# A change to a kernel

A Trainium2 kernel in raw Bass. Each change is traced through the code before it is run; then its result is given, and at the end why.

## The inputs

From the reference program:

~~~python
kernel_name = 'mk_adj_resnorm_d1_adj_r2_fb9445'
_drawn_inputs = setup_inputs
def setup_inputs(seed: int=0):
    np.random.seed(seed)
    _w = jnp.asarray
    def _rec_inputs():
        import jax
        import jax.numpy as jnp
        _gk = jax.random.key(seed)
        x = -9.806e-05 + 1 * jax.random.normal(jax.random.fold_in(_gk, 1), (4096, 64), jnp.float32)
        _w = (1.0 + jnp.arange(4096, dtype=jnp.float32)) ** (-0.5)
        _w = _w / _w.mean()
        _pij = jnp.clip(0.000488281 * _w[:, None] * _w[None, :], 0.0, 1.0)
        _a = jax.random.uniform(jax.random.fold_in(_gk, 2), (4096, 4096)) < _pij
        adj = _a.astype(jnp.int32)
        return (x, adj)
    x, adj = _rec_inputs()
    def _L0_gnn_setup():
        import jax, jax.numpy as jnp
        import numpy as np
        ALPHA = 0.2
        NEG_BIG = -9000000000000000.0
        key = jax.random.key(seed)
        k1, k2, k3, k4, k5 = jax.random.split(key, 5)
        N, M, F_in, F_out = (4096, 4096, 64, 64)
        item_embs = jax.random.normal(k1, (N, F_in), dtype=jnp.float32)
        entity_embs = jax.random.normal(k2, (M, F_in), dtype=jnp.float32)
        adj = jax.random.randint(k3, (N, M), 0, 2, dtype=jnp.int32)
        W = jax.random.normal(k4, (F_in, F_out), dtype=jnp.float32)
        a = jax.random.normal(k5, (2 * F_out, 1), dtype=jnp.float32)
        return {'item_embs': item_embs, 'entity_embs': entity_embs, 'adj': adj, 'W': W, 'a': a}
    _L0_gnn_all = _L0_gnn_setup()
    _L0_gnn_in = {k: v for k, v in _L0_gnn_all.items() if k in ('entity_embs', 'W', 'a')}
    del _L0_gnn_all
    return {'x': x, 'adj': adj, 'L0_gnn_entity_embs': _L0_gnn_in['entity_embs'], 'L0_gnn_W': _L0_gnn_in['W'], 'L0_gnn_a': _L0_gnn_in['a']}
def setup_inputs(seed=0):
    import zlib
    import numpy as np
    out = dict(_drawn_inputs(seed))
    spreads = {}
    factors = {}
    for name, (base, spread) in spreads.items():
        noise = np.random.default_rng([zlib.crc32(name.encode()), seed]).standard_normal(out[name].shape)
        drawn = base * np.exp(spread * noise) if base else spread * noise
        out[name] = jnp.asarray(drawn.astype(out[name].dtype))
    for name, factor in factors.items():
        out[name] = (out[name] * factor).astype(out[name].dtype)
    return out
~~~

## The kernel

This version passes the check below. Parts that the changes do not touch are left out, as marked.

~~~python
import numpy as np
import concourse.bass as bass
from concourse import mybir
from contextlib import ExitStack
P = 128
N, M, F = 4096, 4096, 64
SIZES = (4, 8, 8, 8, 4)
T = max(SIZES)
NG = len(SIZES)
TILE0 = [sum(SIZES[:g]) for g in range(NG)]
NT = N // P
NB = M // P
STEPS = NG * NB
PAIRS = STEPS // 2
GROUP_PAIRS = NB // 2
CHUNK = 4
CHUNKS = STEPS // CHUNK
LATE = NB // CHUNK - 1
RAWS = 5
RING = 44
SLOTS = 5
XS = 4
LAG = 3
CODES = 32
SPAN = 128.0
FLOOR = 100.0
LIFT = 40.0
LN2 = 0.6931471805599453
Q = 32
QUADS = P // Q
ALPHA = 0.2
CLEAR = 120.0
EPS = 1e-5
HIST_LAG = 3
HIST_END = 22
ACC_AT = 2
TURN_SUMS_AT = 5
TURN_BACK_AT = 10
ELU_AT = 14
SQUARE_AT = 21
HIST_COPY_AT = 23
SPREAD_AT = 24
DECODE_AT = 27
ROW_AT = 27
DROW_AT = 28
FEATURES_AT = 11
NONE_AT = (27, 29)
RESCALE_AT = 30
NONE = 40
FINISH_AT = {7: 0, 13: 1, 17: 2, 18: 3, 19: 4, 20: 5, 24: 6, 25: 7}
ROWS = N // 512
CODES_AT = 7
def attention_layernorm(nc, x, adj, ent_blocks, turned_in, weights_in, out):
    fp32, bf16, i32 = mybir.dt.float32, mybir.dt.bfloat16, mybir.dt.int32
    ALU, ACT, AX = mybir.AluOpType, mybir.ActivationFunctionType, mybir.AxisListType
    def rows(a, g):
        part = a[P * TILE0[g]:P * (TILE0[g] + SIZES[g]), :]
        return part.rearrange("(p t) m -> p t m", p=P)
    ctx = ExitStack()
    with ctx:
        def sb(name, shape, dt):
            return ctx.enter_context(nc.sbuf_tensor(name, shape, dt))
        def ps(name, shape, dt):
            return ctx.enter_context(nc.psum_tensor(name, shape, dt))
        def sem(name):
            return ctx.enter_context(nc.semaphore(name))
        raw = sb("raw", [P, RAWS, T, P * CHUNK], bf16)
        mask = sb("mask", [P, RING, P * T], bf16)
        pb = sb("pb", [P, N], fp32)
        ent_sb = sb("ent_sb", [P, NB, F], fp32)
        x_sb = sb("x_sb", [P, NT, F], fp32)
        wts = sb("wts", [P, SLOTS, P * T], fp32)
        xm = sb("xm", [P, XS, P * T], bf16)
        drow = sb("drow", [P, 2, P * T], bf16)
        codes = sb("codes", [P, NB, CODES], bf16)
        ident = sb("ident", [P, P], bf16)
# ... lines 77 to 87 left out
        qcol = sb("qcol", [P, NB], fp32)
        qneg = sb("qneg", [P, NB], fp32)
        place = sb("place", [P, NB], fp32)
        q_bend = sb("q_bend", [P, NB], fp32)
        q_bias = sb("q_bias", [P, NB], fp32)
# ... lines 93 to 99 left out
        shift = sb("shift", [P, 1], fp32)
# ... lines 101 to 104 left out
        qmin_neg = sb("qmin_neg", [P, 1], fp32)
        qinv = sb("qinv", [P, 1], fp32)
        qstep = sb("qstep", [P, 1], fp32)
        qbase = sb("qbase", [P, 1], fp32)
        key_slope = sb("key_slope", [P, 2], fp32)
        key_base = sb("key_base", [P, 1], fp32)
        base_diff = sb("base_diff", [P, 1], fp32)
        p_base = sb("p_base", [P, NT], fp32)
        empty = sb("empty", [P, NT], fp32)
        st = sb("st", [P, 4, T], fp32)
        dcol = sb("dcol", [P, T], bf16)
        ent_part = sb("ent_part", [P, F], fp32)
        minus_one = sb("minus_one", [P, 1], fp32)
# ... lines 118 to 126 left out
        offs = wts[:, 2, 0:NB * CODES].rearrange("p (b k) -> p b k", k=CODES)
        a_rep = wts[0:F, 4, 0:2 * P].rearrange("f (k m) -> f k m", k=2)
        hist_sb = acc_sb
        x_wa1 = mask[:, RING - 8:RING - 4, :].rearrange("p s n -> p (s n)").bitcast(fp32).rearrange("p (t f) -> p t f", f=F)
        pairs = [ps(f"pairs{i}", [P, 2, P * T], bf16) for i in range(2)]
        acc = [ps(f"acc{i}", [P, 512], fp32) for i in range(2)]
        hist = ps("hist", [P, 512], fp32)
        misc = ps("misc", [P, 512], fp32)
        row_ps = misc[:, :].bitcast(bf16)
        w_in = sem("w_in")
        ent_in = sem("ent_in")
# ... lines 138 to 160 left out
        p_rows = sem("p_rows")
# ... lines 162 to 165 left out
        shift_step = sem("shift_step")
        bias_done = sem("bias_done")
        part_done = sem("part_done")
        none_done = sem("none_done")
        none_mm = sem("none_mm")
        pair_mm = sem("pair_mm")
        act_mask_done = sem("act_mask_done")
        dve_mask_done = sem("dve_mask_done")
        hist_mm = sem("hist_mm")
        hist_copied = sem("hist_copied")
        spread_mm = sem("spread_mm")
        st_step = sem("st_step")
# ... lines 178 to 180 left out
        x_done = sem("x_done")
        z_done = sem("z_done")
        w_done = sem("w_done")
# ... lines 184 to 199 left out
        block = ctx.enter_context(nc.Block())
        def cols(g):
            return P * SIZES[g]
        def half(g):
            return SIZES[g] // 2
        def fourth(g):
            return -(-SIZES[g] // QUADS)
        def fourths(g):
            return [(k, t, min(fourth(g), SIZES[g] - t)) for k, t in enumerate(range(0, SIZES[g], fourth(g)))]
        def features_at(g, t):
            at = P * (t % half(g)) + F * (t // half(g))
            return slice(at, at + F)
        def none_half(g):
            return e[:, :, :].rearrange("p t f -> p (t f)")[:, 0:P * half(g)]
        def made_by(s):
            if s < 0:
                return GROUP_PAIRS
            first = NB - (RING - NB)
            return min(PAIRS, (s + RING) // 2 if s >= first else GROUP_PAIRS + GROUP_PAIRS * s // first)
        def by_dve(j):
            g, k = divmod(j, GROUP_PAIRS)
            return g == 0 and k in (13, 15) or g == 1 and k % 2 == 1 or g == 2 and k in (1, 4, 8, 12)
        def by_act(j):
            return j == GROUP_PAIRS - 1 or not by_dve(j)
        def mask_made(engine, j):
            if by_act(j):
                engine.wait_ge(act_mask_done, sum(by_act(k) for k in range(j + 1)))
            if by_dve(j):
                engine.wait_ge(dve_mask_done, sum(by_dve(k) for k in range(j + 1)))
        @block.sync
        def _(sp):
            sp.dma_start(w_sb[:, :], weights_in).then_inc(w_in, 16)
            sp.dma_start(ent_sb[:, :, :], ent_blocks).then_inc(ent_in, 16)
            sp.wait_ge(ent_in, 16)
            for g in range(NG):
                sp.dma_start(x_sb[:, TILE0[g]:TILE0[g] + SIZES[g], :], rows(x, g)).then_inc(x_in, 16)
            for g in range(NG):
                if g < NG - 1:
                    sp.wait_ge(y_done, g + 1)
                else:
                    sp.wait_ge(last_done, 1)
                sp.dma_start(rows(out, g), y[:, 0:SIZES[g], :]).then_inc(out_done, 16)
            sp.wait_ge(out_done, 16 * NG)
        @block.gpsimd
        def _(pool):
            def load(n):
                g, c = divmod(n, NB // CHUNK)
                if n >= RAWS:
                    pool.wait_ge(pair_mm, (n - RAWS + 1) * CHUNK // 2)
                first = CHUNK // 2 if n == LATE else CHUNK
                pool.dma_start(raw[:, n % RAWS, 0:SIZES[g], 0:P * first],
                               rows(adj, g)[:, :, P * CHUNK * c:P * (CHUNK * c + first)]).then_inc(adj_in[n % RAWS], 16)
                if n == LATE:
                    pool.dma_start(raw[:, n % RAWS, 0:SIZES[g], P * first:P * CHUNK],
                                   rows(adj, g)[:, :, P * (CHUNK * c + first):P * CHUNK * (c + 1)]).then_inc(late_in, 16)
            def deviation(g):
                n = SIZES[g]
                pool.wait_ge(var_done, g + 1)
                pool.tensor_tensor(rstd[:, 0:n], var[:, 0:n], mhalf[:, 0:n], ALU.pow).then_inc(rstd_done, 1)
            load(0)
            pool.iota(steps_k[:, :], [[1, CODES]], base=0, channel_multiplier=0,
                      allow_small_or_imprecise_dtypes=True).then_inc(iota_done, 1)
            pool.memset(ident[:, :], 0.0).then_inc(ident_done, 1)
            pool.memset(identf[:, :], 0.0).then_inc(ident_done, 1)
            pool.wait_ge(ident_done, 2)
            pool.affine_select(out=identf[:, :], in_=identf[:, :], compare_op=ALU.not_equal, fill=1.0,
                               base=0, pattern=[[-1, P]], channel_multiplier=1).then_inc(ident_done, 1)
            pool.affine_select(out=ident[:, :], in_=ident[:, :], compare_op=ALU.not_equal, fill=1.0,
                               base=0, pattern=[[-1, P]], channel_multiplier=1).then_inc(ident_done, 1)
            for n in range(1, RAWS):
                load(n)
            deviations = 0
            for n in range(RAWS, CHUNKS):
                load(n)
                if n == (NB * (deviations + 1) + 28 + RING) // CHUNK + RAWS - 1:
                    deviation(deviations)
                    deviations += 1
            for g in range(deviations, NG):
                deviation(g)
        @block.scalar
        def _(act):
            act.wait_ge(const_done, 2)
            act.activation(rstd[:, :], mhalf[:, :], ACT.Exp)
            def p_row(c):
                act.wait_ge(p_mm, c + 1)
                act.activation(pb[:, 512 * c:512 * c + 512], acc[c % 2][:, :], ACT.Copy, scale=1 - ALPHA).then_inc(p_rows, 1)
            def store_pair(j):
                i = 2 * j
                if not by_act(j):
                    return
                act.wait_ge(pair_mm, j + 1)
                if i >= RING:
                    act.wait_ge(x_done, (i - RING) // 2 + 1)
                n = cols(i // NB)
                k = 1 if by_dve(j) else 2
                act.activation(mask[:, i % RING:i % RING + k, 0:n], pairs[j % 2][:, 0:k, 0:n], ACT.Relu,
                               scale=2.0 ** LIFT).then_inc(act_mask_done, 1)
            def copy_hist(g):
                n = P * half(g)
                act.wait_ge(hist_mm, GROUP_PAIRS * (g + 1))
                if g >= 2:
                    act.wait_ge(turn_back_mm, g - 1)
                act.activation(hist_sb[:, 0:n], hist[:, 0:n], ACT.Copy).then_inc(hist_copied, 1)
            def weights(g, b):
                i = NB * g + b
                part = wts[:, i % SLOTS, 0:cols(g)]
                act.wait_ge(z_done, i + 1)
                act.activation(part, part, ACT.Exp, bias=q_bias[:, b:b + 1]).then_inc(w_done, 1)
            def elu(g):
                n = SIZES[g]
                act.wait_ge(att_done, g + 1)
                act.activation(e[:, 0:n, :], y[:, 0:n, :], ACT.Exp).then_inc(elu_done, 1)
            def features(g):
                act.wait_ge(turn_back_mm, g + 1)
                act.wait_ge(sums_taken, g + 1)
                if g:
                    act.wait_ge(out_done, 16 * g)
                for t in range(SIZES[g]):
                    ins = act.activation(y[:, t, :], misc[:, features_at(g, t)], ACT.Copy, scale=total[:, t:t + 1])
                ins.then_inc(feats_taken, 1)
            def rescale(g):
                act.wait_ge(rstd_done, g + 1)
                for t in range(SIZES[g]):
                    ins = act.activation(y[:, t, :], y[:, t, :], ACT.Copy, scale=rstd[:, t:t + 1])
                ins.then_inc(y_done, 1)
            def none_rows(g, k):
                n = P * half(g)
                if k:
                    act.wait_ge(none_mm, 2 * g + 1)
                elif g:
                    act.wait_ge(var_done, g)
                act.activation(none_half(g), drow[:, g % 2, n * k:n * k + n], ACT.Relu, scale=2.0 ** (1 - NONE),
                               bias=minus_one[:, :]).then_inc(none_done, 1)
            def squares(g):
                n = SIZES[g]
                act.wait_ge(centred, g + 1)
                act.activation(e[:, 0:n, :], y[:, 0:n, :], ACT.Square).then_inc(square_done, 1)
            def take_row(g):
                act.wait_ge(row_mm, g + 1)
                if g >= 2:
                    act.wait_ge(x_done, GROUP_PAIRS * (g - 1))
                act.activation(drow[:, g % 2, 0:cols(g)], row_ps[:, 0:cols(g)], ACT.Copy).then_inc(drow_done, 1)
            def take_acc(g):
                act.wait_ge(w_used, NB * (g + 1))
                if g:
                    act.wait_ge(turn_back_mm, g)
                act.wait_ge(spread_mm, min(g + 2, NG))
                rows_of_sums = Q * len(fourths(g))
                features_taken = act.activation(acc_sb[:, 0:P * half(g)], acc[0][:, 0:P * half(g)], ACT.Copy)
                if g + 1 < NG:
                    act.activation(wsum_sb[0:rows_of_sums, 0:P * fourth(g)], acc[1][0:rows_of_sums, 0:P * fourth(g)],
                                   ACT.Copy).then_inc(acc_free, 1)
                else:
                    features_taken.then_inc(acc_free, 1)
            for j in range(GROUP_PAIRS):
                store_pair(j)
                if j == CODES_AT:
                    act.wait_ge(offs_done, 2)
                    act.activation(codes[:, :, :], offs, ACT.Exp, bias=code_bias[:, :], scale=SPAN * LN2).then_inc(codes_done, 1)
                if j == GROUP_PAIRS - 2:
                    p_row(0)
            copy_hist(0)
            for c in range(1, ROWS):
                p_row(c)
            act.wait_ge(bias_done, 1)
            for g in range(NG):
                for b in range(NB):
                    s = NB * g + b
# ... lines 368 to 390 left out
        def _(dve):
            dve.memset(onesf[:, :], 1.0).then_inc(const_done, 1)
            dve.memset(mhalf[:, :], -0.5).then_inc(const_done, 1)
            dve.memset(code_bias[:, :], -FLOOR * LN2).then_inc(const_done, 1)
            dve.memset(minus_one[:, :], -1.0).then_inc(const_done, 1)
            dve.memset(share[:, :], M / P).then_inc(const_done, 1)
            dve.wait_ge(const_done, 1)
            dve.wait_ge(w_in, 16)
            dve.tensor_tensor(a_rep[:, :, :], onesf[0:F, :].unsqueeze(1).to_broadcast([F, 2, P]),
                              w_sb[:, 2 * F:2 * F + 2].unsqueeze(2).to_broadcast([F, 2, P]), ALU.mult).then_inc(rep_done, 1)
            dve.wait_ge(wa_mm, 1)
            dve.tensor_copy(wa_row[:, :, :], acc[0][:, 0:2 * F].rearrange("p (k f) -> p k f", f=F)).then_inc(wa_done, 1)
            dve.wait_ge(wa_done, 1)
            def q_columns():
                dve.wait_ge(ent_in, 16)
                dve.tensor_tensor(ent_wa2[:, :, :], ent_sb[:, :, :], wa_row[:, 1, :].unsqueeze(1).to_broadcast([P, NB, F]),
                                  ALU.mult).then_inc(qcol_step, 1)
                dve.wait_ge(qcol_step, 1)
                dve.tensor_reduce(qcol[:, :], ent_wa2[:, :, :], AX.X, ALU.add).then_inc(qcol_step, 1)
                dve.wait_ge(qcol_step, 2)
                dve.tensor_reduce(qm[:, 0:1], qcol[:, :], AX.X, ALU.max).then_inc(qm_done, 1)
                dve.tensor_scalar(qneg[:, :], qcol[:, :], -1.0, None, ALU.mult).then_inc(qcol_step, 1)
                dve.wait_ge(qcol_step, 3)
                dve.tensor_reduce(qm[:, 1:2], qneg[:, :], AX.X, ALU.max).then_inc(qm_done, 1)
                dve.tensor_scalar(q_bend[:, :], qcol[:, :], ALPHA - 1, None, ALU.mult)
            def q_scale():
                dve.wait_ge(qm_mm, 1)
                dve.tensor_reduce(q_two[:, :], misc[0:2, 0:P], AX.X, ALU.max).then_inc(q_two_done, 1)
                dve.wait_ge(q_two_done, 1)
                dve.wait_ge(ident_done, 3)
                dve.tensor_scalar(q_diag[:, :], identf[0:2, 0:2], q_two[:, :], None, ALU.mult).then_inc(q_diag_done, 1)
                dve.wait_ge(qg_mm, 1)
                dve.tensor_copy(qg[:, :], misc[:, P:P + 2]).then_inc(qg_done, 1)
                dve.wait_ge(qg_done, 1)
                dve.tensor_tensor(qabs[:, :], qg[:, 0:1], qg[:, 1:2], ALU.max)
                dve.tensor_tensor(qrange[:, :], qg[:, 0:1], qg[:, 1:2], ALU.add).then_inc(q_step, 1)
                dve.wait_ge(q_step, 1)
                dve.tensor_scalar(margin[:, :], qrange[:, :], 0.01, 1e-6, ALU.mult, ALU.add).then_inc(q_step, 1)
                dve.wait_ge(q_step, 2)
                dve.scalar_tensor_tensor(margin[:, :], qabs[:, :], 1e-4, margin[:, :], ALU.mult, ALU.add).then_inc(q_step, 1)
                dve.wait_ge(q_step, 3)
                dve.tensor_tensor(qmin_neg[:, :], qg[:, 1:2], margin[:, :], ALU.add)
                dve.scalar_tensor_tensor(qrange[:, :], margin[:, :], 2.0, qrange[:, :], ALU.mult, ALU.add).then_inc(q_step, 1)
                dve.wait_ge(q_step, 4)
                dve.tensor_scalar(qstep[:, :], qrange[:, :], 1.0 / (CODES * SPAN), None, ALU.mult)
                dve.tensor_scalar(qrange[:, :], qrange[:, :], 1.0 / CODES, None, ALU.mult).then_inc(q_step, 1)
                dve.wait_ge(q_step, 5)
                dve.reciprocal(qinv[:, :], qrange[:, :])
                dve.scalar_tensor_tensor(qbase[:, :], qstep[:, :], FLOOR - LIFT - 127.0, qmin_neg[:, :], ALU.mult,
                                         ALU.subtract).then_inc(q_step, 1)
                dve.wait_ge(q_step, 6)
                dve.tensor_scalar(key_slope[:, 0:1], qstep[:, :], -1.0, None, ALU.mult)
                dve.tensor_scalar(key_slope[:, 1:2], qstep[:, :], -ALPHA, None, ALU.mult)
                dve.tensor_scalar(place[:, :], qcol[:, :], qmin_neg[:, :], qinv[:, :], ALU.add, ALU.mult).then_inc(q_step, 1)
                dve.wait_ge(q_step, 7)
                dve.wait_ge(iota_done, 1)
                dve.tensor_tensor(offs, place[:, :].unsqueeze(2).to_broadcast([P, NB, CODES]),
                                  steps_k[:, :].unsqueeze(1).to_broadcast([P, NB, CODES]), ALU.subtract).then_inc(offs_done, 1)
                dve.wait_ge(offs_done, 1)
                dve.tensor_scalar(offs, offs, 1.0, None, ALU.min).then_inc(offs_done, 1)
                dve.tensor_scalar(steps_key[:, :], steps_k[:, :], SPAN, None, ALU.mult)
                for c in range(2):
                    dve.tensor_tensor(stack[:, c, :], identf[:, 2 * Q * c:2 * Q * c + Q], identf[:, 2 * Q * c + Q:2 * Q * c + 2 * Q],
                                      ALU.add).then_inc(stack_done, 1)
            def p_columns():
                dve.wait_ge(x_in, 16 * NG)
                dve.tensor_tensor(x_wa1[:, :, :], x_sb[:, :, :], wa_row[:, 0, :].unsqueeze(1).to_broadcast([P, NT, F]),
                                  ALU.mult).then_inc(pcol_step, 1)
                dve.wait_ge(pcol_step, 1)
                dve.tensor_reduce(pcol[:, :], x_wa1[:, :, :], AX.X, ALU.add).then_inc(pcol_step, 1)
                dve.wait_ge(pcol_step, 2)
                dve.tensor_reduce(p_top[:, :], pcol[:, :], AX.X, ALU.max).then_inc(p_top_done, 1)
            def p_highest():
                dve.wait_ge(p_top_mm, 1)
                dve.tensor_reduce(p_all[0:1, :], misc[0:1, 320:320 + P], AX.X, ALU.max).then_inc(p_all_done, 1)
            def find_shift():
                dve.wait_ge(p_all_mm, 1)
                dve.tensor_scalar(reach[:, :], misc[:, 448:449], qg[:, 0:1], 0.0, ALU.add, ALU.max).then_inc(shift_step, 1)
                dve.tensor_scalar(shift[:, :], qg[:, 0:1], ALPHA, CLEAR, ALU.mult, ALU.add).then_inc(shift_step, 1)
                dve.wait_ge(shift_step, 2)
                dve.scalar_tensor_tensor(shift[:, :], reach[:, :], 1 - ALPHA, shift[:, :], ALU.mult, ALU.add).then_inc(shift_step, 1)
                dve.wait_ge(shift_step, 3)
                dve.tensor_scalar(q_bias[:, :], qcol[:, :], shift[:, :], None, ALU.subtract).then_inc(bias_done, 1)
                dve.tensor_tensor(base_diff[:, :], shift[:, :], qbase[:, :], ALU.subtract).then_inc(shift_step, 1)
                dve.scalar_tensor_tensor(key_base[:, :], qbase[:, :], -ALPHA, shift[:, :], ALU.mult, ALU.add).then_inc(shift_step, 1)
                dve.wait_ge(shift_step, 5)
                dve.tensor_scalar(p_base[:, :], pcol[:, :], ALPHA - 1, base_diff[:, :], ALU.mult, ALU.add).then_inc(shift_step, 1)
            def decode(g):
                m = SIZES[g]
                s = slice(TILE0[g], TILE0[g] + m)
                n = 7 * g
                found = misc[:, 0:CODES * m].rearrange("p (t k) -> p t k", k=CODES)
                key_of = lambda a: a[:, 0:m, :]
                dve.wait_ge(spread_mm, g + 1)
                dve.scalar_tensor_tensor(key_of(above), found, 0.0, steps_key[:, :].unsqueeze(1).to_broadcast([P, m, CODES]),
                                         ALU.is_gt, ALU.mult).then_inc(st_step, 1)
                dve.wait_ge(st_step, n + 1)
                dve.scalar_tensor_tensor(key_of(above), found.bitcast(i32), 2.0 ** -23, key_of(above), ALU.mult,
                                         ALU.add).then_inc(st_step, 1)
                dve.wait_ge(st_step, n + 2)
                dve.tensor_reduce(st[:, 3, 0:m].rearrange("p (c r) -> p r c", c=2),
                                  key_of(above).rearrange("p (r c) k -> p r c k", c=2), AX.X, ALU.max).then_inc(st_step, 1)
                dve.wait_ge(st_step, n + 3)
                if g == 0:
                    dve.wait_ge(shift_step, 6)
                dve.scalar_tensor_tensor(st[:, 0, 0:m], st[:, 3, 0:m], key_slope[:, 0:1], p_base[:, s], ALU.mult,
                                         ALU.add).then_inc(st_step, 1)
                dve.tensor_scalar(st[:, 1, 0:m], st[:, 3, 0:m], key_slope[:, 1:2], key_base[:, :], ALU.mult,
                                  ALU.add).then_inc(st_step, 1)
                dve.tensor_scalar(empty[:, s], st[:, 3, 0:m], 1.0, None, ALU.is_le).then_inc(st_step, 1)
                dve.wait_ge(st_step, n + 6)
                dve.tensor_tensor(st[:, 2, 0:m], st[:, 0, 0:m], st[:, 1, 0:m], ALU.min).then_inc(st_step, 1)
                dve.wait_ge(st_step, n + 7)
                if g:
                    dve.wait_ge(row_mm, g)
                dve.scalar_tensor_tensor(dcol[:, 0:m], empty[:, s], 2.0 ** NONE, st[:, 2, 0:m], ALU.mult,
                                         ALU.max).then_inc(d_done, 1)
            def take_row(g):
                dve.wait_ge(row_mm, g + 1)
                dve.tensor_copy(drow[:, g % 2, 0:cols(g)], row_ps[:, 0:cols(g)]).then_inc(drow_done, 1)
            def store_pair(j):
                i = 2 * j
                if not by_dve(j):
                    return
                dve.wait_ge(pair_mm, j + 1)
                if i >= RING:
                    dve.wait_ge(x_done, (i - RING) // 2 + 1)
                n = cols(i // NB)
                k = 1 if by_act(j) else 0
                dve.tensor_scalar(mask[:, i % RING + k:i % RING + 2, 0:n], pairs[j % 2][:, k:2, 0:n], 2.0 ** LIFT, 0.0,
                                  ALU.mult, ALU.max).then_inc(dve_mask_done, 1)
            def masked(j):
                i = 2 * j
                g, n = i // NB, cols(i // NB)
                mask_made(dve, j)
                dve.wait_ge(drow_done, g + 1)
                if i >= XS:
                    dve.wait_ge(z_done, i - XS + 2)
                dve.tensor_tensor(xm[:, i % XS:i % XS + 2, 0:n], mask[:, i % RING:i % RING + 2, 0:n],
                                  drow[:, g % 2, 0:n].unsqueeze(1).to_broadcast([P, 2, n]), ALU.min).then_inc(x_done, 1)
            def exponents(g, b):
                i, n = NB * g + b, cols(g)
                if i >= SLOTS:
                    dve.wait_ge(w_used, i - SLOTS + 1)
                dve.wait_ge(x_done, i // 2 + 1)
                dve.scalar_tensor_tensor(wts[:, i % SLOTS, 0:n], pb[:, P * TILE0[g]:P * TILE0[g] + n], q_bend[:, b:b + 1],
                                         xm[:, i % XS, 0:n], ALU.max, ALU.add).then_inc(z_done, 1)
            fin = [0]
            def fin_wait():
                dve.wait_ge(fin_step, fin[0])
            def fin_inc(ins):
                fin[0] += 1
                ins.then_inc(fin_step, 1)
            def totals(g, sums):
                k, c, n = len(fourths(g)), fourth(g), SIZES[g]
                order = lambda a: a.rearrange("p (k c) -> p k c", c=c)
                dve.wait_ge(turn_sums_mm, g + 1)
                dve.reciprocal(order(total[:, 0:n]), sums[:, 0:QUADS * c].rearrange("p (c k) -> p k c", k=QUADS)[:, 0:k, :]
                               ).then_inc(sums_taken, 1)
            def finish(g, part):
                n = SIZES[g]
                y_g, e_g, x_gr = y[:, 0:n, :], e[:, 0:n, :], x_sb[:, TILE0[g]:TILE0[g] + n, :]
                spread = lambda a: a[:, 0:n].unsqueeze(2).to_broadcast([P, n, F])
                if part == 0:
                    totals(g, misc if g + 1 < NG else hist)
                elif part == 1:
                    dve.wait_ge(feats_taken, g + 1)
                    dve.tensor_tensor(y_g, y_g, x_gr, ALU.add).then_inc(att_done, 1)
                elif part == 2:
                    dve.wait_ge(att_done, g + 1)
                    dve.wait_ge(elu_done, g + 1)
                    fin_inc(dve.scalar_tensor_tensor(y_g, y_g, 0.0, x_gr, ALU.max, ALU.add))
                elif part == 3:
                    fin_wait()
                    fin_inc(dve.scalar_tensor_tensor(y_g, e_g, 1.0, y_g, ALU.min, ALU.add))
                elif part == 4:
                    fin_wait()
                    fin_inc(dve.tensor_reduce(mean[:, 0:n], y_g, AX.X, ALU.add))
                elif part == 5:
                    fin_wait()
                    dve.scalar_tensor_tensor(y_g, spread(mean), -1.0 / F, y_g, ALU.mult, ALU.add).then_inc(centred, 1)
                elif part == 6:
                    dve.wait_ge(square_done, g + 1)
                    fin_inc(dve.tensor_reduce(var[:, 0:n], e_g, AX.X, ALU.add))
                elif part == 7:
                    fin_wait()
                    dve.tensor_scalar(var[:, 0:n], var[:, 0:n], 1.0 / F, EPS, ALU.mult, ALU.add).then_inc(var_done, 1)
                else:
                    dve.wait_ge(centred, g + 1)
                    dve.wait_ge(rstd_done, g + 1)
                    dve.tensor_tensor(y_g, y_g, spread(rstd), ALU.mult).then_inc(last_done, 1)
            def finish_last():
# ... lines 583 to 598 left out
                dve.wait_ge(centred, NG)
                dve.tensor_tensor(e_g, y_g, y_g, ALU.mult).then_inc(square_done, 1)
                for part in (6, 7, 8):
                    finish(g, part)
            def entity_part(k):
                f = slice(0, Q) if k == 0 else slice(Q, F)
                dve.tensor_reduce(ent_part[:, f], ent_sb[:, :, f].rearrange("p b f -> p f b"), AX.X, ALU.add).then_inc(part_done, 1)
            q_columns()
            q_scale()
            p_columns()
            p_highest()
            find_shift()
            for j in range(GROUP_PAIRS):
                store_pair(j)
                if by_dve(j):
                    entity_part(j // (GROUP_PAIRS - 1))
            decode(0)
            take_row(0)
            masked(0)
            dve.wait_ge(p_rows, 1)
            for g in range(NG):
                for b in range(NB):
                    s = NB * g + b
                    for j in range(made_by(s - 2), made_by(s - 1)):
                        store_pair(j)
                    if g and b in FINISH_AT:
                        finish(g - 1, FINISH_AT[b])
                    if g + 1 < NG and b == DECODE_AT:
                        decode(g + 1)
                    exponents(g, b)
                    if s == 2:
                        dve.wait_ge(p_rows, ROWS)
                    if b % 2 == 0 and s + 2 < STEPS:
                        masked(s // 2 + 1)
            finish_last()
        @block.tensor
        def _(pe):
            pe.wait_ge(w_in, 16)
            pe.wait_ge(rep_done, 1)
            for k in range(2):
                ins = pe.matmul(acc[0][:, F * k:F * k + F], a_rep[:, k, :], w_sb[:, 0:F], start=True, stop=True)
            ins.then_inc(wa_mm, 1)
            def q_highest():
                pe.wait_ge(qm_done, 2)
                pe.wait_ge(ident_done, 3)
                pe.matmul(misc[0:2, 0:P], qm[:, :], identf[:, :], start=True, stop=True).then_inc(qm_mm, 1)
            def q_to_all():
                pe.wait_ge(q_diag_done, 1)
                pe.matmul(misc[:, P:P + 2], onesf[0:2, :], q_diag[:, :], start=True, stop=True).then_inc(qg_mm, 1)
            def p_row(c):
                pe.wait_ge(pcol_step, 2)
                if c >= 2:
                    pe.wait_ge(p_rows, c - 1)
                for t in range(4):
                    ins = pe.transpose(acc[c % 2][:, P * t:P * t + P], pcol[:, 4 * c + t:4 * c + t + 1].to_broadcast([P, P]), identf[:, :])
                ins.then_inc(p_mm, 1)
            def p_highest():
                pe.wait_ge(p_top_done, 1)
                pe.matmul(misc[0:1, 320:320 + P], p_top[:, :], identf[:, :], start=True, stop=True).then_inc(p_top_mm, 1)
            def p_to_all():
                pe.wait_ge(p_all_done, 1)
                pe.matmul(misc[:, 448:449], onesf[0:1, :], p_all[0:1, :], start=True, stop=True).then_inc(p_all_mm, 1)
            def turn_pair(j):
                n = 2 * j // CHUNK
                pe.wait_ge(adj_in[n % RAWS], 16 * (n // RAWS + 1))
                if j == GROUP_PAIRS - 1:
                    pe.wait_ge(late_in, 16)
                if j >= 2:
                    mask_made(pe, j - 2)
                for k in range(2):
                    i = 2 * j + k
                    at = P * (i % CHUNK)
                    for t in range(SIZES[i // NB]):
                        ins = pe.transpose(pairs[j % 2][:, k, P * t:P * t + P], raw[:, n % RAWS, t, at:at + P], ident[:, :])
                ins.then_inc(pair_mm, 1)
            def add_hist(j):
                g, pair = divmod(j, GROUP_PAIRS)
                n = P * half(g)
                mask_made(pe, j)
                if j == 0:
                    pe.wait_ge(codes_done, 1)
                if g and pair == 0:
                    pe.wait_ge(hist_copied, g)
                for k in range(2):
                    i = 2 * j + k
                    for c in range(2):
                        to = Q * (2 * c + k)
                        ins = pe.matmul(hist[to:to + Q, 0:n], codes[:, i % NB, :], mask[:, i % RING, n * c:n * c + n],
                                        start=(pair == 0), stop=(pair == GROUP_PAIRS - 1))
                ins.then_inc(hist_mm, 1)
            def spread_hist(g):
                pe.wait_ge(hist_copied, g + 1)
                pe.wait_ge(stack_done, 2)
                if g == 0:
                    pe.wait_ge(shift_step, 3)
                if g >= 2:
                    pe.wait_ge(feats_taken, g - 1)
                for r in range(half(g)):
                    ins = pe.matmul(misc[:, 2 * CODES * r:2 * CODES * r + 2 * CODES], hist_sb[:, P * r:P * r + P],
                                    stack[:, :, :].rearrange("p c k -> p (c k)"), start=True, stop=True)
                ins.then_inc(spread_mm, 1)
            def make_row(g):
                pe.wait_ge(d_done, g + 1)
                for t in range(SIZES[g]):
                    ins = pe.transpose(row_ps[:, P * t:P * t + P], dcol[:, t:t + 1].to_broadcast([P, P]), ident[:, :])
                ins.then_inc(row_mm, 1)
            def weigh(g, b):
                i = NB * g + b
# ... lines 707 to 750 left out
            def turn_back(g):
                if g + 1 < NG:
                    pe.wait_ge(sums_taken, g + 1)
                else:
                    pe.wait_ge(acc_free, NG)
                    pe.wait_ge(drow_done, NG)
                for t in range(half(g)):
                    ins = pe.transpose(misc[:, P * t:P * t + P], acc_sb[:, P * t:P * t + P], identf[:, :])
                ins.then_inc(turn_back_mm, 1)
            hists = [0]
            def hist_to(pair):
                while hists[0] < pair:
                    add_hist(hists[0])
                    hists[0] += 1
# ... lines 765 to 808 left out
def kernel(x, adj, L0_gnn_entity_embs, L0_gnn_W, L0_gnn_a):
# ... lines 810 to 815 left out
    ent_blocks = ent.reshape(NB, P, F).transpose(1, 0, 2)
# ... lines 817 to 821 left out
    args = {k: nc.dram_tensor(f"{k}_dram", v.shape, mybir.dt.from_np(v.dtype), kind="ExternalInput").ap()
            for k, v in arrays.items()}
    out = nc.dram_tensor("out_dram", (N, F), mybir.dt.float32, kind="ExternalOutput").ap()
# ... lines 825 to 828 left out
~~~

## The check

Each version is built for the chip and then run in the instruction-level simulator with its race detector on. The run must end, and the outputs must be finite and agree with the reference within bounds. A version can fail by a data race, a semaphore race, a deadlock, NaN or inf, wrong values, a read of memory that it has not written, or a refusal by the build. The simulator fills memory that was never written with NaN and refuses most reads of bytes that still belong to an earlier tile.

## Change 1, to the kernel above

~~~diff
--- before.py
+++ after.py
@@ -21,15 +21,17 @@
 SLOTS = 5
 XS = 4
 LAG = 3
+TURNED = 4
 CODES = 32
 SPAN = 128.0
 FLOOR = 100.0
-LIFT = 40.0
 LN2 = 0.6931471805599453
 Q = 32
 QUADS = P // Q
 ALPHA = 0.2
 CLEAR = 120.0
+LEVELS = 84
+ONE = 48
 EPS = 1e-5
 HIST_LAG = 3
 HIST_END = 22
@@ -52,6 +54,7 @@
 CODES_AT = 7
 def attention_layernorm(nc, x, adj, ent_blocks, turned_in, weights_in, out):
     fp32, bf16, i32 = mybir.dt.float32, mybir.dt.bfloat16, mybir.dt.int32
+    fp8, u8, u16, i16 = mybir.dt.float8e3, mybir.dt.uint8, mybir.dt.uint16, mybir.dt.int16
     ALU, ACT, AX = mybir.AluOpType, mybir.ActivationFunctionType, mybir.AxisListType
     def rows(a, g):
         part = a[P * TILE0[g]:P * (TILE0[g] + SIZES[g]), :]
@@ -64,13 +67,13 @@
             return ctx.enter_context(nc.psum_tensor(name, shape, dt))
         def sem(name):
             return ctx.enter_context(nc.semaphore(name))
-        raw = sb("raw", [P, RAWS, T, P * CHUNK], bf16)
-        mask = sb("mask", [P, RING, P * T], bf16)
+        raw = sb("raw", [P, RAWS, T, P * CHUNK], fp8)
+        mask = sb("mask", [P, RING // 2, P * T], u16)
         pb = sb("pb", [P, N], fp32)
         ent_sb = sb("ent_sb", [P, NB, F], fp32)
         x_sb = sb("x_sb", [P, NT, F], fp32)
         wts = sb("wts", [P, SLOTS, P * T], fp32)
-        xm = sb("xm", [P, XS, P * T], bf16)
+        xm = sb("xm", [P, XS // 2, P * T], u16)
         drow = sb("drow", [P, 2, P * T], bf16)
         codes = sb("codes", [P, NB, CODES], bf16)
         ident = sb("ident", [P, P], bf16)
@@ -111,6 +114,14 @@
         base_diff = sb("base_diff", [P, 1], fp32)
         p_base = sb("p_base", [P, NT], fp32)
         empty = sb("empty", [P, NT], fp32)
+        level = sb("level", [P, T], i16)
+        span = sb("span", [P, 1], fp32)
+        span_inv = sb("span_inv", [P, 1], fp32)
+        unit = sb("unit", [P, 1], fp32)
+        p_scale = sb("p_scale", [P, 1], fp32)
+        q_scaled = sb("q_scaled", [P, 1], fp32)
+        level_of = sb("level_of", [P, 1], fp32)
+        x_wa1 = sb("x_wa1", [P, NT, F], fp32)
         st = sb("st", [P, 4, T], fp32)
         dcol = sb("dcol", [P, T], bf16)
         ent_part = sb("ent_part", [P, F], fp32)
@@ -127,8 +138,7 @@
         offs = wts[:, 2, 0:NB * CODES].rearrange("p (b k) -> p b k", k=CODES)
         a_rep = wts[0:F, 4, 0:2 * P].rearrange("f (k m) -> f k m", k=2)
         hist_sb = acc_sb
-        x_wa1 = mask[:, RING - 8:RING - 4, :].rearrange("p s n -> p (s n)").bitcast(fp32).rearrange("p (t f) -> p t f", f=F)
-        pairs = [ps(f"pairs{i}", [P, 2, P * T], bf16) for i in range(2)]
+        pairs = [ps(f"pairs{i}", [P, P * T], bf16) for i in range(TURNED)]
         acc = [ps(f"acc{i}", [P, 512], fp32) for i in range(2)]
         hist = ps("hist", [P, 512], fp32)
         misc = ps("misc", [P, 512], fp32)
@@ -169,8 +179,7 @@
         none_done = sem("none_done")
         none_mm = sem("none_mm")
         pair_mm = sem("pair_mm")
-        act_mask_done = sem("act_mask_done")
-        dve_mask_done = sem("dve_mask_done")
+        mask_done = sem("mask_done")
         hist_mm = sem("hist_mm")
         hist_copied = sem("hist_copied")
         spread_mm = sem("spread_mm")
@@ -216,21 +225,22 @@
                 return GROUP_PAIRS
             first = NB - (RING - NB)
             return min(PAIRS, (s + RING) // 2 if s >= first else GROUP_PAIRS + GROUP_PAIRS * s // first)
-        def by_dve(j):
-            g, k = divmod(j, GROUP_PAIRS)
-            return g == 0 and k in (13, 15) or g == 1 and k % 2 == 1 or g == 2 and k in (1, 4, 8, 12)
-        def by_act(j):
-            return j == GROUP_PAIRS - 1 or not by_dve(j)
+        def slot(j):
+            return j % (RING // 2)
         def mask_made(engine, j):
-            if by_act(j):
-                engine.wait_ge(act_mask_done, sum(by_act(k) for k in range(j + 1)))
-            if by_dve(j):
-                engine.wait_ge(dve_mask_done, sum(by_dve(k) for k in range(j + 1)))
+            engine.wait_ge(mask_done, j + 1)
+        def half_of(pair_tile, dtype, k, at, n):
+            return pair_tile[:, at:at + n].bitcast(dtype).rearrange("p (n h) -> p n h", h=2)[:, :, k]
+        def load_entities(engine, k):
+            src = ent_blocks.rearrange("(p h) (r c) f -> h c p r f", h=2, c=2)
+            dst = ent_sb[:, :, :].rearrange("p (r h) f -> h p r f", h=2)
+            for c in range(2):
+                engine.dma_start(dst[k, c * P // 2:(c + 1) * P // 2], src[k, c]).then_inc(ent_in, 16)
         @block.sync
         def _(sp):
             sp.dma_start(w_sb[:, :], weights_in).then_inc(w_in, 16)
-            sp.dma_start(ent_sb[:, :, :], ent_blocks).then_inc(ent_in, 16)
-            sp.wait_ge(ent_in, 16)
+            load_entities(sp, 0)
+            sp.wait_ge(ent_in, 64)
             for g in range(NG):
                 sp.dma_start(x_sb[:, TILE0[g]:TILE0[g] + SIZES[g], :], rows(x, g)).then_inc(x_in, 16)
             for g in range(NG):
@@ -278,22 +288,21 @@
                 deviation(g)
         @block.scalar
         def _(act):
+            load_entities(act, 1)
             act.wait_ge(const_done, 2)
             act.activation(rstd[:, :], mhalf[:, :], ACT.Exp)
             def p_row(c):
                 act.wait_ge(p_mm, c + 1)
-                act.activation(pb[:, 512 * c:512 * c + 512], acc[c % 2][:, :], ACT.Copy, scale=1 - ALPHA).then_inc(p_rows, 1)
+                if c == 0:
+                    act.wait_ge(bias_done, 2)
+                act.activation(pb[:, 512 * c:512 * c + 512], acc[c % 2][:, :], ACT.Copy, scale=p_scale[:, :]).then_inc(p_rows, 1)
             def store_pair(j):
                 i = 2 * j
-                if not by_act(j):
-                    return
                 act.wait_ge(pair_mm, j + 1)
                 if i >= RING:
                     act.wait_ge(x_done, (i - RING) // 2 + 1)
                 n = cols(i // NB)
-                k = 1 if by_dve(j) else 2
-                act.activation(mask[:, i % RING:i % RING + k, 0:n], pairs[j % 2][:, 0:k, 0:n], ACT.Relu,
-                               scale=2.0 ** LIFT).then_inc(act_mask_done, 1)
+                act.copy(mask[:, slot(j), 0:n].bitcast(i32), pairs[j % TURNED][:, 0:n].bitcast(i32)).then_inc(mask_done, 1)
             def copy_hist(g):
                 n = P * half(g)
                 act.wait_ge(hist_mm, GROUP_PAIRS * (g + 1))
@@ -304,7 +313,7 @@
                 i = NB * g + b
                 part = wts[:, i % SLOTS, 0:cols(g)]
                 act.wait_ge(z_done, i + 1)
-                act.activation(part, part, ACT.Exp, bias=q_bias[:, b:b + 1]).then_inc(w_done, 1)
+                act.activation(part, part, ACT.Exp, bias=q_bias[:, b:b + 1], scale=unit[:, :]).then_inc(w_done, 1)
             def elu(g):
                 n = SIZES[g]
                 act.wait_ge(att_done, g + 1)
@@ -361,7 +370,7 @@
             copy_hist(0)
             for c in range(1, ROWS):
                 p_row(c)
-            act.wait_ge(bias_done, 1)
+            act.wait_ge(bias_done, 3)
             for g in range(NG):
                 for b in range(NB):
                     s = NB * g + b
@@ -402,7 +411,7 @@
             dve.tensor_copy(wa_row[:, :, :], acc[0][:, 0:2 * F].rearrange("p (k f) -> p k f", f=F)).then_inc(wa_done, 1)
             dve.wait_ge(wa_done, 1)
             def q_columns():
-                dve.wait_ge(ent_in, 16)
+                dve.wait_ge(ent_in, 64)
                 dve.tensor_tensor(ent_wa2[:, :, :], ent_sb[:, :, :], wa_row[:, 1, :].unsqueeze(1).to_broadcast([P, NB, F]),
                                   ALU.mult).then_inc(qcol_step, 1)
                 dve.wait_ge(qcol_step, 1)
@@ -412,7 +421,6 @@
                 dve.tensor_scalar(qneg[:, :], qcol[:, :], -1.0, None, ALU.mult).then_inc(qcol_step, 1)
                 dve.wait_ge(qcol_step, 3)
                 dve.tensor_reduce(qm[:, 1:2], qneg[:, :], AX.X, ALU.max).then_inc(qm_done, 1)
-                dve.tensor_scalar(q_bend[:, :], qcol[:, :], ALPHA - 1, None, ALU.mult)
             def q_scale():
                 dve.wait_ge(qm_mm, 1)
                 dve.tensor_reduce(q_two[:, :], misc[0:2, 0:P], AX.X, ALU.max).then_inc(q_two_done, 1)
@@ -436,7 +444,7 @@
                 dve.tensor_scalar(qrange[:, :], qrange[:, :], 1.0 / CODES, None, ALU.mult).then_inc(q_step, 1)
                 dve.wait_ge(q_step, 5)
                 dve.reciprocal(qinv[:, :], qrange[:, :])
-                dve.scalar_tensor_tensor(qbase[:, :], qstep[:, :], FLOOR - LIFT - 127.0, qmin_neg[:, :], ALU.mult,
+                dve.scalar_tensor_tensor(qbase[:, :], qstep[:, :], FLOOR - 127.0, qmin_neg[:, :], ALU.mult,
                                          ALU.subtract).then_inc(q_step, 1)
                 dve.wait_ge(q_step, 6)
                 dve.tensor_scalar(key_slope[:, 0:1], qstep[:, :], -1.0, None, ALU.mult)
@@ -473,12 +481,22 @@
                 dve.tensor_scalar(q_bias[:, :], qcol[:, :], shift[:, :], None, ALU.subtract).then_inc(bias_done, 1)
                 dve.tensor_tensor(base_diff[:, :], shift[:, :], qbase[:, :], ALU.subtract).then_inc(shift_step, 1)
                 dve.scalar_tensor_tensor(key_base[:, :], qbase[:, :], -ALPHA, shift[:, :], ALU.mult, ALU.add).then_inc(shift_step, 1)
+                dve.scalar_tensor_tensor(span[:, :], qmin_neg[:, :], ALPHA, shift[:, :], ALU.mult, ALU.add).then_inc(shift_step, 1)
                 dve.wait_ge(shift_step, 5)
                 dve.tensor_scalar(p_base[:, :], pcol[:, :], ALPHA - 1, base_diff[:, :], ALU.mult, ALU.add).then_inc(shift_step, 1)
+                dve.wait_ge(shift_step, 7)
+                dve.reciprocal(span_inv[:, :], span[:, :]).then_inc(shift_step, 1)
+                dve.tensor_scalar(unit[:, :], span[:, :], 1.0 / (3 * LEVELS), None, ALU.mult).then_inc(bias_done, 1)
+                dve.wait_ge(shift_step, 8)
+                dve.tensor_scalar(p_scale[:, :], span_inv[:, :], (1 - ALPHA) * 3 * LEVELS, None, ALU.mult).then_inc(bias_done, 1)
+                dve.tensor_scalar(q_scaled[:, :], span_inv[:, :], (ALPHA - 1) * 3 * LEVELS, None, ALU.mult).then_inc(shift_step, 1)
+                dve.tensor_scalar(level_of[:, :], span_inv[:, :], float(LEVELS), None, ALU.mult).then_inc(shift_step, 1)
+                dve.wait_ge(shift_step, 9)
+                dve.tensor_scalar(q_bend[:, :], qcol[:, :], q_scaled[:, :], None, ALU.mult).then_inc(shift_step, 1)
             def decode(g):
                 m = SIZES[g]
                 s = slice(TILE0[g], TILE0[g] + m)
-                n = 7 * g
+                n = 8 * g
                 found = misc[:, 0:CODES * m].rearrange("p (t k) -> p t k", k=CODES)
                 key_of = lambda a: a[:, 0:m, :]
                 dve.wait_ge(spread_mm, g + 1)
@@ -492,33 +510,24 @@
                                   key_of(above).rearrange("p (r c) k -> p r c k", c=2), AX.X, ALU.max).then_inc(st_step, 1)
                 dve.wait_ge(st_step, n + 3)
                 if g == 0:
-                    dve.wait_ge(shift_step, 6)
+                    dve.wait_ge(shift_step, 11)
                 dve.scalar_tensor_tensor(st[:, 0, 0:m], st[:, 3, 0:m], key_slope[:, 0:1], p_base[:, s], ALU.mult,
                                          ALU.add).then_inc(st_step, 1)
                 dve.tensor_scalar(st[:, 1, 0:m], st[:, 3, 0:m], key_slope[:, 1:2], key_base[:, :], ALU.mult,
                                   ALU.add).then_inc(st_step, 1)
-                dve.tensor_scalar(empty[:, s], st[:, 3, 0:m], 1.0, None, ALU.is_le).then_inc(st_step, 1)
+                dve.tensor_scalar(empty[:, s], st[:, 3, 0:m], 1.0, 2.0 ** NONE, ALU.is_le, ALU.mult).then_inc(st_step, 1)
                 dve.wait_ge(st_step, n + 6)
                 dve.tensor_tensor(st[:, 2, 0:m], st[:, 0, 0:m], st[:, 1, 0:m], ALU.min).then_inc(st_step, 1)
                 dve.wait_ge(st_step, n + 7)
+                dve.tensor_scalar(level[:, 0:m], st[:, 2, 0:m], level_of[:, :], LEVELS + 1.0, ALU.mult, ALU.min).then_inc(st_step, 1)
+                dve.wait_ge(st_step, n + 8)
                 if g:
                     dve.wait_ge(row_mm, g)
-                dve.scalar_tensor_tensor(dcol[:, 0:m], empty[:, s], 2.0 ** NONE, st[:, 2, 0:m], ALU.mult,
+                dve.scalar_tensor_tensor(dcol[:, 0:m], level[:, 0:m], 3.0 / ONE, empty[:, s], ALU.mult,
                                          ALU.max).then_inc(d_done, 1)
             def take_row(g):
                 dve.wait_ge(row_mm, g + 1)
                 dve.tensor_copy(drow[:, g % 2, 0:cols(g)], row_ps[:, 0:cols(g)]).then_inc(drow_done, 1)
-            def store_pair(j):
-                i = 2 * j
-                if not by_dve(j):
-                    return
-                dve.wait_ge(pair_mm, j + 1)
-                if i >= RING:
-                    dve.wait_ge(x_done, (i - RING) // 2 + 1)
-                n = cols(i // NB)
-                k = 1 if by_act(j) else 0
-                dve.tensor_scalar(mask[:, i % RING + k:i % RING + 2, 0:n], pairs[j % 2][:, k:2, 0:n], 2.0 ** LIFT, 0.0,
-                                  ALU.mult, ALU.max).then_inc(dve_mask_done, 1)
             def masked(j):
                 i = 2 * j
                 g, n = i // NB, cols(i // NB)
@@ -526,15 +535,14 @@
                 dve.wait_ge(drow_done, g + 1)
                 if i >= XS:
                     dve.wait_ge(z_done, i - XS + 2)
-                dve.tensor_tensor(xm[:, i % XS:i % XS + 2, 0:n], mask[:, i % RING:i % RING + 2, 0:n],
-                                  drow[:, g % 2, 0:n].unsqueeze(1).to_broadcast([P, 2, n]), ALU.min).then_inc(x_done, 1)
+                dve.tensor_tensor(xm[:, j % (XS // 2), 0:n], mask[:, slot(j), 0:n], drow[:, g % 2, 0:n], ALU.mult).then_inc(x_done, 1)
             def exponents(g, b):
                 i, n = NB * g + b, cols(g)
                 if i >= SLOTS:
                     dve.wait_ge(w_used, i - SLOTS + 1)
                 dve.wait_ge(x_done, i // 2 + 1)
                 dve.scalar_tensor_tensor(wts[:, i % SLOTS, 0:n], pb[:, P * TILE0[g]:P * TILE0[g] + n], q_bend[:, b:b + 1],
-                                         xm[:, i % XS, 0:n], ALU.max, ALU.add).then_inc(z_done, 1)
+                                         half_of(xm[:, i // 2 % (XS // 2), :], u8, b % 2, 0, n), ALU.max, ALU.add).then_inc(z_done, 1)
             fin = [0]
             def fin_wait():
                 dve.wait_ge(fin_step, fin[0])
@@ -608,10 +616,8 @@
             p_columns()
             p_highest()
             find_shift()
-            for j in range(GROUP_PAIRS):
-                store_pair(j)
-                if by_dve(j):
-                    entity_part(j // (GROUP_PAIRS - 1))
+            for k in range(2):
+                entity_part(k)
             decode(0)
             take_row(0)
             masked(0)
@@ -619,8 +625,6 @@
             for g in range(NG):
                 for b in range(NB):
                     s = NB * g + b
-                    for j in range(made_by(s - 2), made_by(s - 1)):
-                        store_pair(j)
                     if g and b in FINISH_AT:
                         finish(g - 1, FINISH_AT[b])
                     if g + 1 < NG and b == DECODE_AT:
@@ -663,13 +667,12 @@
                 pe.wait_ge(adj_in[n % RAWS], 16 * (n // RAWS + 1))
                 if j == GROUP_PAIRS - 1:
                     pe.wait_ge(late_in, 16)
-                if j >= 2:
-                    mask_made(pe, j - 2)
-                for k in range(2):
-                    i = 2 * j + k
-                    at = P * (i % CHUNK)
-                    for t in range(SIZES[i // NB]):
-                        ins = pe.transpose(pairs[j % 2][:, k, P * t:P * t + P], raw[:, n % RAWS, t, at:at + P], ident[:, :])
+                if j >= TURNED:
+                    mask_made(pe, j - TURNED)
+                i = 2 * j
+                at = P * (i % CHUNK)
+                for t in range(SIZES[i // NB]):
+                    ins = pe.transpose(pairs[j % TURNED][:, P * t:P * t + P], raw[:, n % RAWS, t, at:at + 2 * P].bitcast(bf16), ident[:, :])
                 ins.then_inc(pair_mm, 1)
             def add_hist(j):
                 g, pair = divmod(j, GROUP_PAIRS)
@@ -683,7 +686,7 @@
                     i = 2 * j + k
                     for c in range(2):
                         to = Q * (2 * c + k)
-                        ins = pe.matmul(hist[to:to + Q, 0:n], codes[:, i % NB, :], mask[:, i % RING, n * c:n * c + n],
+                        ins = pe.matmul(hist[to:to + Q, 0:n], codes[:, i % NB, :], half_of(mask[:, slot(j), :], fp8, k, n * c, n),
                                         start=(pair == 0), stop=(pair == GROUP_PAIRS - 1))
                 ins.then_inc(hist_mm, 1)
             def spread_hist(g):
~~~

### Trace

1. The diff in order.
- Constants: `LIFT` goes; `TURNED = 4`, `LEVELS = 84`, `ONE = 48` come.
- Buffers: `raw` becomes fp8; `mask` [P, 22, 1024] u16; `xm` [P, 2, 1024] u16; new `level`, `span`, `span_inv`, `unit`, `p_scale`, `q_scaled`, `level_of`, and `x_wa1` as its own tile.
- PSUM: `pairs` becomes four [P, 1024] bf16 tiles.
- Semaphores: one `mask_done` replaces two.
- Helpers `slot`, `half_of`, `load_entities`; entity loads on two queues, `ent_in` waited at 64.
- ACT: `p_row` scales by `p_scale`, `store_pair` becomes an i32 copy, `weights` scales by `unit`, later wait `bias_done` 3.
- DVE: `find_shift` grows, `decode` takes 8 steps, its `store_pair` goes, `masked` multiplies, `exponents` reads u8 halves.
- PE: one transpose per pair and t; `add_hist` reads fp8 halves.

2. PSUM space. Each `pairs` tile is 1024 * 2 = 2048 bytes, one bank. Four of them, two `acc`, `hist` and `misc` make 8 banks. That is the whole PSUM and it fits.

3. SBUF space. `raw` was 5*8*512*2 = 40960 bytes and is now 20480. `mask` was 44*2048 = 90112 and is now 45056. `xm` falls from 8192 to 4096. `x_wa1` adds 32*64*4 = 8192. The total shrinks by far more than it grows.

4. Do entity rows still match the mask? `load_entities` puts `ent_blocks[2p+k, 2r+c]` at partition 64c+p, block 2r+k; that is entity 256r + 128c + 2p + k. `turn_pair` reads `raw[..., at:at+2 * P].bitcast(bf16)`, 128 two-byte elements, so partition q gets entities 256r+2q and 256r+2q+1. With q = 64c+p the two agree, and byte k belongs to block 2r+k, which is what `half_of(..., b % 2, ...)` selects.

5. Does `ent_in` reach 64? Sync issues two DMAs and ACT two, each adding 16: 64. Both waiters ask for the full total, so a partial mix of increments cannot satisfy them.

6. Slots. `slot(j) = j % 22`; at j = 22, i = 44 = `RING`, and ACT waits `x_done` >= 1, which is `masked(0)`. At j = 79, slot 13 was last j = 57, and the wait is (158-44)//2+1 = 58. For `pairs`, `turn_pair(4)` waits `mask_done` 1, so bank 0 has been read. For `xm`, `masked(2)` waits `z_done` 2, the two readers of slot 0. These hold.

7. Arithmetic. The code takes fp8 1.0 as byte 48. A pair with both set is 0x3030; times level/16 it gives 771*level, so each byte holds 3*level. The largest level is 85, giving 255 and 65535. The bf16 `drow` holds 85/16 exactly. An empty row has zero mask, so 2^40 times 0 stays 0.

8. `act.copy(mask[...].bitcast(i32), pairs[...].bitcast(i32))`: is it bit exact? ScalarE computes in fp32, according to the Trainium skill's ScalarE page. 0x30303030 has 30 bits, with fp32 spacing 64 there, so the low byte 0x30 would round to 0x40 if the copy converts. This happens only where the top and bottom bytes are both set, rare with this sparse adjacency. Whether an integer copy with equal dtypes converts on ScalarE is not stated for this form, so it stays an open value risk.

9. `shift_step` counts. reach 1, shift 2, shift 3, base_diff 4, key_base 5, span 6, p_base 7, span_inv 8, q_scaled 9, level_of 10, q_bend 11. `unit` and `span_inv` read `span` after the wait at 7; `p_scale` reads `span_inv` after 8; `q_bend` reads `q_scaled` after 9. `decode(0)` waits 11. Each DVE reader is covered.

10. `bias_done` counts. `q_bias` is increment 1. Then `dve.tensor_scalar(unit[:, :], ...).then_inc(bias_done, 1)` is increment 2. Then comes `dve.wait_ge(shift_step, 8)`, and only after it `dve.tensor_scalar(p_scale[:, :], ...).then_inc(bias_done, 1)`, increment 3.

11. Who reads `p_scale` first? ACT in `p_row(0)`: `if c == 0: act.wait_ge(bias_done, 2)`, then an activation with `scale=p_scale[:, :]`. The value 2 is met by `q_bias` and `unit`. The write of `p_scale` is increment 3, so this wait does not cover it.

12. Does another edge cover it? Before `p_row(0)` ACT waits `p_mm` 1, whose PE transposes wait `pcol_step` 2, set earlier on DVE. It has also waited `pair_mm` 15; `turn_pair(14)` needs `adj_in` and `mask_done` 11, made by ACT itself. `codes_done` rests on `offs_done`, from `q_scale`. `spread_hist(0)` waits `shift_step` 3, below 8, and needs `hist_copied`, which ACT makes only after `p_row(0)`. `late_in` is a DMA. Could the left-out PE order carry an edge? The printed DVE signals after `p_scale` are `bias_done` 3, `shift_step` 9 to 11, `part_done`, and those of `decode` onward. `part_done` counts entity sums, for PE sums work in left-out lines; nothing printed places a wait on it before `turn_pair(14)` or `p_row(0)`. The only full wait, `act.wait_ge(bias_done, 3)`, comes after all eight `p_row` calls.

13. So the ACT read and DVE write of `p_scale` are unordered. In time DVE may be long finished while ACT works through fifteen pairs, so the values may be right, but a race detector goes by edges. If ACT were early, it would read unwritten bytes.

14. Deadlock? DVE reaches `find_shift` with no mask wait. ACT's new wait in `p_row(0)` needs `p_all_mm`; in the passing version `turn_pair(15)` needed DVE's mask 13, made after `find_shift`, so PE issues `p_to_all` before that and needs only ACT masks ACT has made by then. No cycle follows.

15. Removed DVE `store_pair` took its `pair_mm` and `x_done` waits with it; ACT keeps both. `masked` waits `mask_done` and `drow_done`.

16. Weighing: the missing edge on `p_scale` holds on every schedule and is met at `p_row(0)`, before any output. The integer copy in step 8 is a possible value error, and mixed fp8/bf16 matmul a smaller build risk. The forecast is a data race on `p_scale`.

Verdict before the run: it fails with a data race (chance of passing: 7 in 100).

### Result

The version was refused by the build.

~~~text
AssertionError: Cannot rearrange SBTensorHandle or PSumTensorHandle across different partitions
  line 828, in kernel: attention_layernorm(nc, **args, out=out)
  line 239, in attention_layernorm: @block.sync
  line 242, in _: load_entities(sp, 0)
  line 236, in load_entities: dst = ent_sb[:, :, :].rearrange("p (r h) f -> h p r f", h=2)
~~~

## Trying a fix

The build stops at line 236, in `load_entities(sp, 0)` called from line 242. `ent_sb` has partitions in dim 0, and the pattern "p (r h) f -> h p r f" puts `h` in front of `p`. The Trainium skill's SBUF page says that an operand's partitions come from dim 0 alone, so the view is refused before any DMA is made. The change wrote it, for both queues. The `src` pattern also leads with `h`, but `ent_blocks` lies in DRAM; the other printed SBUF rearranges keep `p` first. A repair must keep `p` first: with "p (r h) f -> p h r f", slicing 64 partitions and taking index `k` names the same blocks 2r+k. The build hid the missing edge of steps 10 to 12 too: `p_row(0)` must await `p_scale`, increment 3 of `bias_done`.

~~~diff
--- before.py
+++ after.py
@@ -234,7 +234,7 @@
         def load_entities(engine, k):
             src = ent_blocks.rearrange("(p h) (r c) f -> h c p r f", h=2, c=2)
-            dst = ent_sb[:, :, :].rearrange("p (r h) f -> h p r f", h=2)
+            dst = ent_sb[:, :, :].rearrange("p (r h) f -> p h r f", h=2)
             for c in range(2):
-                engine.dma_start(dst[k, c * P // 2:(c + 1) * P // 2], src[k, c]).then_inc(ent_in, 16)
+                engine.dma_start(dst[c * P // 2:(c + 1) * P // 2, k, :, :], src[k, c]).then_inc(ent_in, 16)
         @block.sync
         def _(sp):
@@ -295,5 +295,5 @@
                 act.wait_ge(p_mm, c + 1)
                 if c == 0:
-                    act.wait_ge(bias_done, 2)
+                    act.wait_ge(bias_done, 3)
                 act.activation(pb[:, 512 * c:512 * c + 512], acc[c % 2][:, :], ACT.Copy, scale=p_scale[:, :]).then_inc(p_rows, 1)
             def store_pair(j):
~~~

Both sides of each entity DMA are [64, 16, 64], the four destinations are disjoint, and `ent_in` still reaches 64. The wait at 3 orders `p_scale` before its first reader; between increment 2 and that increment `find_shift` waits only for DVE's own `shift_step` 8, so it should add no cycle beyond the wait at 2. Hidden faults remain possible: the i32 copy of step 8 may round 0x30303030, and the fp8 matmul beside bf16 `codes` may be refused. Those weigh about as much as a pass. Chance of passing: 57 in 100.

The patched version passed the check.

The run confirms the patched version in the simulator; it was not run on a chip. For the check the patch cures the refusal and keeps both entity queues. No run tested the wait at 3 alone. That wait needs `find_shift`, which waits for `p_all_mm`; the place of `p_to_all` in PE's order lies in left-out lines, so only the run shows that no cycle follows. Two corrections: "before any DMA is made" overlooks line 241's `w_sb` DMA, and in `a_rep` the partition dimension that stays first is named `f`, not `p`.

## Why change 1 failed

The rule that decides the case is the message's own: a `rearrange` of an `SBTensorHandle` or `PSumTensorHandle` may not move the partition dimension, even where a later index would restore its place. The Trainium skill's page on SBUF gives the related rule for an operand. Before the change these lines could not break it: `sp.dma_start(ent_sb[:, :, :], ent_blocks)` used the tile without any rearrange.

On a chip. The build refuses this version, so no program exists and nothing reaches a chip.

The trace in hindsight. Step 4 went wrong. Its mapping of entities to `partition 64c+p`, block 2r+k is right, but it took the view as legal without asking where p stands in it. The printed declaration `ent_sb = sb("ent_sb", [P, NB, F], fp32)` shows that p is the partition.

Step 16 therefore ranked wrongly: a build refusal comes before any race.

The second fault, in steps 10 to 13, was read from the code: `p_row(0)` waits for `bias_done` 2, while `p_scale` is written by the third increment, and no printed edge covers that read. Whether the race detector would have reported it was not run. The patched version waits for 3. The value risk in step 8 stands in the patched version too, in the same copy, and the check passed there.

To carry over. When a change adds a `rearrange` on an SBUF or PSUM tensor, check that the partition dimension stays first in the view itself, even if a later index would bring it back; correct element mapping does not make the view legal.
